# A change to a kernel

A Trainium2 kernel in raw Bass. Each change is traced through the code before it is run; then its result is given, and at the end why.

## The inputs

From the reference program:

~~~python
kernel_name = 'mk_cond_seq_d4_seqx_r8_4514a8'
~~~

The reference program's inputs, by name, type and shape:

~~~text
x: float32 [32, 128, 144]
cond_1152: float32 [32, 144]
L0_cond_w_mod: float32 [144, 864]
L0_cond_b_mod: float32 [864]
L0_cond_w_qkv: float32 [144, 432]
L0_cond_b_qkv: float32 [432]
L0_cond_g_q: float32 [9]
L0_cond_g_k: float32 [9]
L0_cond_w_proj: float32 [144, 144]
L0_cond_b_proj: float32 [144]
L0_cond_w1: float32 [144, 576]
L0_cond_b1: float32 [576]
L0_cond_w2: float32 [576, 144]
L0_cond_b2: float32 [144]
L1_cond_P: float32 [144, 64]
L1_cond_W: float32 [2016, 144]
L1_cond_b: float32 [2016]
L2_cond_W_qkv: float32 [144, 432]
L2_cond_b_qkv: float32 [432]
L2_cond_W_proj: float32 [144, 144]
L2_cond_b_proj: float32 [144]
L2_cond_W_fc1: float32 [144, 576]
L2_cond_b_fc1: float32 [576]
L2_cond_W_fc2: float32 [576, 144]
L2_cond_b_fc2: float32 [144]
L2_cond_W_ada: float32 [144, 864]
L2_cond_b_ada: float32 [864]
L3_cond_w_adaln: float32 [144, 864]
L3_cond_b_adaln: float32 [864]
L3_cond_w_qkv: float32 [144, 432]
L3_cond_b_qkv: float32 [432]
L3_cond_w_proj: float32 [144, 144]
L3_cond_b_proj: float32 [144]
L3_cond_w_gate: float32 [144, 4]
L3_cond_w1: float32 [4, 144, 576]
L3_cond_b1: float32 [4, 576]
L3_cond_w2: float32 [4, 576, 144]
L3_cond_b2: float32 [4, 144]
~~~

## The kernel

This version passes the check below. Parts that the changes do not touch are left out, as marked.

~~~python
from collections import deque
from contextlib import ExitStack
import numpy as np
import concourse.bass as bass
from concourse import mybir
F32 = mybir.dt.float32
F32R = mybir.dt.float32r
BF = mybir.dt.bfloat16
ALU = mybir.AluOpType
ACT = mybir.ActivationFunctionType
AX = mybir.AxisListType
B, T, C, NH, HD, FF, D = 32, 128, 144, 16, 9, 576, 64
G = 4
NG = B // G
# ... lines 15 to 20 left out
NE = {0: 1, 2: 1, 3: 4}
FCOLS = {l: NE[l] * FF + 64 for l in LAY}
NA = len(LAY) * B
# ... lines 24 to 30 stand in the diff
KAT = 548
PIECES = []
for l_, part_, width_ in ((0, "q", 432), (0, "f", FCOLS[0]), (2, "q", 432), (2, "f", FCOLS[2]), (3, "q", 432),
                          (3, "f", FCOLS[3])):
    PIECES += [(l_, part_, c, min(SGC, width_ - c)) for c in range(0, width_, SGC)]
def last_piece(l, part):
    return max(j for j, p in enumerate(PIECES) if p[0] == l and p[1] == part)
# ... lines 38 to 49 left out
def bank_kind(stage):
    if stage in ("s1", "s2"):
        return "S"
# ... lines 53 to 75 stand in the diff
        return p
    def lane(self, n, more=0):
# ... lines 78 to 96 stand in the diff
        return self.lane(cols(o))
# ... lines 98 to 112 stand in the diff
        return self.part(60 + 6.4 * cols(o))
    def bn_stats(self, o, x):
        return self.lane(cols(x))
# ... lines 116 to 127 stand in the diff
def plan(probes, place, ignored):
# ... lines 129 to 147 stand in the diff
    value = {}
    heads = {e: {} for e in engines}
    for e in engines:
        for s in parts[e]:
# ... lines 152 to 158 left out
    idle = {kind: deque(numbers) for kind, numbers in BANKS.items()}
    held, bank, before, last = {}, {}, {}, {}
    doing, running, loaded = {e: None for e in engines}, {e: False for e in engines}, "exp"
# ... lines 162 to 168 stand in the diff
        c = freed_by(*s)
        own = {sem for e in engines for x in (s, c) for p in parts[e].get(x, ()) for sem, _ in p.signals}
        return all(met([x for x in p.waits if x[0] not in own]) for e in ("act", "dve") for p in parts[e].get(c, ()))
    def could(e, s):
        if s[0] in MIXED and mixed[e][0] != s or not met(parts[e][s][0].waits):
# ... lines 174 to 181 left out
    def begin(e):
# ... lines 183 to 193 left out
        if kind:
# ... lines 195 to 197 left out
            else:
                bank[s] = (idle["B"] or idle["S"]).popleft(),
            before[s] = {last[b] for b in bank[s] if b in last}
# ... lines 201 to 207 stand in the diff
            if e == "pe" and gap is None and (idle["S"] or idle["B"]):
                gap = now, (idle["S"] or idle["B"])[-1]
            return
        if e == "pe":
            if gap is not None and doing[e][1] == 0:
                hums = int((now - gap[0] - HUM[1]) / HUM[0] / slow)
                work.append((gap[0], gap[0] + hums * HUM[0] * slow))
                for _ in range(hums):
# ... lines 216 to 221 stand in the diff
        if not met(p.waits):
            return
        ns = p.ns
        if p.table in ("exp", "gelu") and p.table != loaded:
# ... lines 226 to 231 stand in the diff
        count += 1
    def slowness():
        nonlocal slow, window
        while window <= now:
# ... lines 236 to 246 left out
    while events:
        first = min(events)
        events.remove(first)
        now, _, e, signal = first
        if signal:
            value[signal[0]] = value.get(signal[0], 0) + signal[1]
        else:
            s, k = doing[e]
# ... lines 255 to 261 stand in the diff
                doing[e] = None
                if s in todo:
                    todo[s].discard(e)
                    if not todo[s]:
                        for use in held.pop(s, ()):
                            for b in bank[use]:
                                idle["S" if b in BANKS["S"] else "B"].append(b)
                                last[b] = use
        if not events or min(events)[0] > now:
            for e in engines:
# ... lines 272 to 305 stand in the diff
        for hf in range(2):
            put(s + 0.1 * hf, "ma", l, hf)
            put(s + 0.1 * hf + 0.05, "mc", l, hf)
        for k, stage in enumerate(("ms", "mo", "mv")):
# ... lines 310 to 406 left out
        self.engine, self.met = engine, {}
    def wait_ge(self, sem, value):
        if value > self.met.get(sem, 0) or isinstance(self.engine, Probe):
            self.met[sem] = value
            self.engine.wait_ge(SEM[sem], value)
SEM = {}
# ... lines 413 to 415 left out
def at(name, i=0, k=0):
    return name, PER.get(name, 1) * i + k + 1
def program(nc, a, out):
    SEM.clear()
    st = ExitStack()
    with st:
        def sb(name, shape, dt=F32):
            return st.enter_context(nc.sbuf_tensor("s_" + name, shape, dt))
        def pst(name, shape, dt=F32):
            return st.enter_context(nc.psum_tensor("p_" + name, shape, dt))
        X = sb("X", [128, B, C])
        eye = sb("eye", [128, 128])
        ltm = sb("ltm", [128, 64])
        half = sb("half", [128, 32])
        halfp = sb("halfp", [128, 1])
        WQ, WF, wp, packC, packP, w2, b1 = {}, {}, {}, {}, {}, {}, {}
        for l in LAY:
            if l == 2:
# ... lines 434 to 445 stand in the diff
                return early.enter_context(nc.sbuf_tensor("s_" + name, shape, F32))
            SC = eb("SC", [128, NPAIR, 2, D])
            RW1 = [eb(f"RW1{i}", [128, 512]) for i in range(2)]
            RW2 = [eb(f"RW2{i}", [128, 512]) for i in range(2)]
            VR = [eb(f"VR{i}", [32, 512]) for i in range(2)]
            HS = eb("HS", [128, NPAIR, D])
            CS2 = eb("CS2", [128, 32, HD])
            MRS = [eb(f"MRS{i}", [32, 4, 80]) for i in range(2)]
            condT1, condT2 = eb("cT1", [128, B]), eb("cT2", [17, B])
# ... lines 455 to 462 stand in the diff
            ZT, WZ = RW1
            Q2, Q3 = (RW2[i][:, 0:4 * D].rearrange("p (a b) -> p a b", a=4) for i in range(2))
        def split_tiles(name, n, width):
            return tuple(sb(f"{name}{x}{n}", [80 if x == "s" else 128, width], F32R) for x in "hls")
# ... lines 467 to 469 left out
        WF[3], WQ[3] = split_tiles("WF", 3, FCOLS[3]), split_tiles("WQ", 3, 432)
        WF[0], WQ[0] = split_tiles("WF", 0, FCOLS[0]), split_tiles("WQ", 0, 432)
# ... lines 472 to 476 left out
        VA = [sb(f"VA{i}", [128, NH, 32]) for i in range(NVA)]
        KT = [sb(f"KT{i}", [128, 4, 128], F32R) for i in range(NT)]
        QT = [sb(f"QT{i}", [128, 4, 128], F32R) for i in range(NT)]
# ... lines 480 to 492 left out
        XTM = split_tiles("XM", 0, 512)
        FA = (sb("FA1", [128, 256]), sb("FA2", [80, 256]))
        FM = (sb("FM1", [128, 512]), sb("FM2", [80, 512]))
# ... lines 496 to 499 left out
        H = [sb(f"H{i}", [128, 5, 512]) for i in range(2)]
        MA = [CQ[i][:].rearrange("p a b -> p (a b)").rearrange("p (n c) -> p n c", n=2) for i in range(2)]
        rt, rw, rt3 = sb("rt", [128, 8, 16]), sb("rw", [128, 2, 16]), sb("rt3", [128, 2, 64])
# ... lines 503 to 508 left out
        osc = [nc.dram_tensor(f"heads{i}", (128, 512), F32, kind="Internal").ap() for i in range(2)]
# ... lines 510 to 580 left out
        bank = {(s, i): SB[0] if bank_kind(s) == "S" else BK[0] for s, i in place if bank_kind(s)}
# ... lines 582 to 599 left out
        def sync_program(e):
# ... lines 601 to 603 left out
            e.dma_start(eye[:], a["eye"]).then_inc(SEM["d_first"], 16)
            for l in (0,):
                e.dma_start(MODS[l][0][0][:, 0:864], a[f"mod{l}"][0:128]).then_inc(SEM[f"d_mod{l}"], 16)
                e.dma_start(MODS[l][0][1][:, 0:864], a[f"mod{l}"][128:145]).then_inc(SEM[f"d_mod{l}"], 16)
            xr = a["x"].rearrange("b t c -> t b c")
# ... lines 609 to 615 stand in the diff
                    l = i[0]
                    if l == 3:
                        w.wait_ge(*at("mod_mm", 1, 1))
                    e.dma_start(WM[1][0][:, 0:864], a[f"mod{l}"][0:128]).then_inc(SEM[f"d_mod{l}"], 16)
                    e.dma_start(WM[1][1][:, 0:864], a[f"mod{l}"][128:145]).then_inc(SEM[f"d_mod{l}"], 16)
# ... lines 621 to 631 left out
                elif stage == "pk":
                    l, part = i
# ... lines 634 to 642 left out
                elif stage == "wd":
                    j = i[0]
                    l, part, c0, c = PIECES[j]
# ... lines 646 to 670 left out
                elif stage == "od":
# ... lines 672 to 678 left out
                    heads = osc[k].rearrange("(a d) (j x) -> a d j x", a=4, j=2)
# ... lines 680 to 725 left out
            w.wait_ge("out", 16 * NG)
        def gpsimd_program(e):
# ... lines 728 to 734 left out
                w.wait_ge("z_misc", NVA + k + 1)
                e.memset(stack(k, 1)[:, :, 27:29].bitcast(F32), 1.0).then_inc(SEM["z_qk"], 1)
            e.memset(XHA[:], 0.0).then_inc(SEM["z_pool"], 1)
            e.memset(XHM[:], 0.0).then_inc(SEM["z_pool"], 1)
            e.memset(halfp[:], 0.5).then_inc(SEM["z_pool"], 1)
            e.memset(sc[:], 0.0).then_inc(SEM["z_pool"], 1)
            w.wait_ge("d_small", 32)
            def normal_rest(bs, MV, VE, XH, done):
                for k, b in enumerate(bs):
                    e.tensor_scalar(XH[:, k, 128:208].rearrange("p (a c) -> p a c", c=16)[:, 0:5:2, :],
                                    X[:, b, 128:144].unsqueeze(1).to_broadcast([128, 3, 16]), MV[:, k, 0:1], VE[:, 1, k:k + 1],
                                    ALU.subtract, ALU.mult).then_inc(SEM[done], 1)
            for stage, i in steps["pool"]:
                if stage == "ln":
                    u = i[0]
                    w.wait_ge(*at("ln_v", u))
                    e.tensor_tensor(VEA[:, 1, :], VEA[:, 0, :], half[:, 0:2], ALU.pow).then_inc(SEM["ln_p"], 1)
                elif stage == "xh":
                    u = i[0]
                    w.wait_ge(*at("ln_p", u))
                    w.wait_ge("z_pool", 4)
# ... lines 756 to 769 left out
                    e.tensor_tensor(OC[n % 2][0:72, :], OC[n % 2][0:72, :], RB[n % 2][:, :], ALU.mult).then_inc(SEM["ml"], 1)
# ... lines 771 to 781 left out
                    e.tensor_tensor(VEM[:, 1, :], VEM[:, 0, :], half[:, 0:G], ALU.pow).then_inc(SEM["mlp"], 1)
# ... lines 783 to 796 left out
        def scalar_program(e):
# ... lines 798 to 810 left out
            for stage, i in steps["act"]:
# ... lines 812 to 820 left out
                elif stage == "wt":
# ... lines 822 to 824 left out
                    W_ = (WQ if part == "q" else WF)[l]
# ... lines 826 to 897 left out
                elif stage == "ex":
                    n = i[0]
                    w.wait_ge(*at("s2", n))
                    if n >= 2:
                        w.wait_ge(*at("pv", n - 2))
                    elif n == 0:
                        w.wait_ge(*at("mod_mm", 0, 1))
                    e.activation(Pm[n % 2][:, :], bank["s2", i][:, :], ACT.Exp, scale=SCALE).then_inc(SEM["ex"], 1)
                elif stage == "oe":
                    n = i[0]
                    w.wait_ge(*at("pv", n))
                    if n >= 2:
                        w.wait_ge(f"d_ot{n % 2}", 16 * (n // 2))
                    e.copy(OT[n % 2][:], bank["pv", i][:, :]).then_inc(SEM["oe"], 1)
                elif stage == "mxe":
                    m, k = i
                    l, b = LAY[m // NG], G * (m % NG) + k
# ... lines 915 to 922 stand in the diff
                    modulate(l, 2, b, FM[0][:, 128 * k:128 * k + 128], FM[1][:, 128 * k:128 * k + 128], bank["mxt", i],
                             *(("mxe1a", j + 1) if l == 0 else ("mxe1v", j + 1 - B)), "mxe2", j + 1)
                elif stage == "mxs":
                    m = i[0]
# ... lines 927 to 932 stand in the diff
                    e.copy(XTM[2][:, :], FM[1][:, :]).then_inc(SEM["mxsh"], 1)
                elif stage == "rt":
                    m = i[0] - 2 * NG
                    w.wait_ge(*at("rtv", m))
                    w.wait_ge(*at("rtd", m))
                    e.activation(rt[:, 3, :], rt[:, 2, :], ACT.Exp).then_inc(SEM["rta"], 1)
                elif stage == "ue":
# ... lines 940 to 942 left out
                    w.wait_ge(*at("up", k, c))
# ... lines 944 to 959 left out
                elif stage == "rz":
# ... lines 961 to 965 left out
                    e.copy(ZT[:, :], bank["ru", i][:, :]).then_inc(SEM["rz"], 1)
                elif stage == "rw":
# ... lines 968 to 971 left out
                    for t in range(2):
                        half_of = lambda x: x[64 * t:64 * t + 64, :].rearrange("p (a b) -> p a b", a=4)[:, t:4:2, :]
                        ins = e.copy(half_of(WZ), half_of(bank["rr", i]))
                    ins.then_inc(SEM["rw"], 1)
# ... lines 976 to 981 stand in the diff
                    e.activation(JS[:, 0:C - k], bank["qb", i][0:64, 0:C - k], ACT.Square, accum_out=sc[:, 0:1]).then_inc(SEM["qc"], 1)
                elif stage == "qv":
                    w.wait_ge(*at("wyt", 0))
                    e.copy(V1[:, :], bank["qv", i][:, 0:64])
                    e.copy(V2[:, :], bank["qv", i][0:16, 64:128]).then_inc(SEM["wya"], 1)
                elif stage == "qx":
                    w.wait_ge(*at("wyt", 2 + 2 * i[0]))
                    e.copy(YB[:, 0, :], bank["qx", i][0:64, 0:64]).then_inc(SEM["wya"], 1)
                elif stage == "qw":
                    w.wait_ge(*at("wyt", 14))
                    e.mul(YB[:, :, :], bank["qw", i][0:64, 0:64].unsqueeze(1).to_broadcast([64, 2, D]), -1.0).then_inc(SEM["wya"], 1)
                elif stage == "qu":
# ... lines 994 to 1000 stand in the diff
                    if n >= 2:
                        w.wait_ge(f"d_vr{n % 2}", 16 * (n // 2))
                    e.copy(VR[n % 2][:, :], bank["e1", i][0:32, :]).then_inc(SEM["e1c"], 1)
                elif stage == "e5":
                    n = i[0]
                    w.wait_ge(*at("e5", n))
                    e.mul(HS[:, 4 * n:4 * n + 4, :], bank["e5", i][:, 0:256].rearrange("p (a b) -> p a b", a=4), -1.0).then_inc(
                        SEM["e5a"], 1)
                elif stage == "sq":
                    k, n = i
                    w.wait_ge(*at("sq", k, n))
                    bv = bank["sq", i][:, :].rearrange("p (a b) -> p a b", a=4)
                    e.mul(SC[:, 4 * n:4 * n + 4, 1, :], bv[:, :, 0:64], -2.0).then_inc(SEM["sqc"], 1)
        def vector_program(e):
            w = Waits(e)
            chain = [0]
            def link(ins):
                chain[0] += 1
                ins.then_inc(SEM["dseq"], 1)
            def after():
# ... lines 1021 to 1026 stand in the diff
                link(e.memset(t[:], 0.0))
                after()
                link(e.memset(t[:, 0:4:2, 16:49:32], 1.0))
            link(e.memset(sT2[:], 1.0))
            w.wait_ge("sil_a", 2)
            for k, (cT, ex, sT, n) in enumerate(((condT1, ex1, sT1, 128), (condT2, ex2, sT2, 16))):
# ... lines 1033 to 1036 left out
                e.tensor_tensor(sT[0:n, :], ex[0:n, :], cT[0:n, :], ALU.mult).then_inc(SEM["sil"], 1)
# ... lines 1038 to 1049 left out
            for stage, i in steps["dve"]:
                if stage == "ms":
# ... lines 1052 to 1058 left out
                    for q, kind in enumerate((SH_A, SC_A, SH_M, SC_M)):
                        ins = e.tensor_copy(mrs[:, q, :].rearrange("p (a c) -> p a c", c=16)[:, 0:5:2, :],
# ... lines 1061 to 1076 left out
                elif stage == "wc":
# ... lines 1078 to 1082 left out
                    for n, d in ((128, SG), (80, SGS)):
# ... lines 1084 to 1090 left out
                        ins = e.tensor_tensor(v, v, s.unsqueeze(2).to_broadcast([n, NH, HD]), ALU.subtract)
# ... lines 1092 to 1095 left out
                elif stage == "wl":
                    j = i[0]
                    l, part, c0, c = PIECES[j]
                    k, r = j % NSG, slice(c0, c0 + c)
                    W_ = (WQ if part == "q" else WF)[l]
# ... lines 1101 to 1146 left out
                    e.tensor_scalar(s[:, 2, :], s[:, 0, :], 1.0 / HD, EPS, ALU.mult, ALU.add).then_inc(SEM["n1"], 1)
# ... lines 1148 to 1156 left out
                    e.tensor_tensor(CQ[n % 2][:, 0:NH, :], CQ[n % 2][:, 0:NH, :], gqk[:, 0:NH, :], ALU.mult).then_inc(SEM["n2"], 1)
# ... lines 1158 to 1165 left out
                    e.tensor_tensor(low_parts(n), src, high_parts(n).bitcast(F32), ALU.subtract).then_inc(SEM["r1"], 1)
# ... lines 1167 to 1171 left out
                    e.tensor_copy(QT[n % NT][:], bank["qt", i][:, :].rearrange("p (j t) -> p j t", j=4)).then_inc(
                        SEM["qev"], 1)
# ... lines 1174 to 1178 left out
                    e.tensor_reduce(MX[n % 2][:, :], bank["s1", i][:, :].rearrange("p (h k) -> p h k", h=NH), AX.X, ALU.max,
                                    negate=True).then_inc(SEM["mx"], 1)
# ... lines 1181 to 1188 left out
                    e.tensor_tensor(q[:, NH:2 * NH], f[:, :], q[:, 0:NH].bitcast(F32), ALU.subtract).then_inc(SEM["mq"], 1)
# ... lines 1190 to 1197 left out
                    e.tensor_tensor(GA[n % NGA][:], bank["pj", i][:, 0:C], GA[n % NGA][:], ALU.mult).then_inc(SEM["py"], 1)
# ... lines 1199 to 1207 left out
                elif stage == "mxh":
                    m = i[0]
                    g = m % NG
                    w.wait_ge(*at("mlp", m))
                    w.wait_ge("z_pool", 4)
                    if m:
                        w.wait_ge(*at("mxt", m - 1, G - 1))
                    normal(range(G * g, G * g + G), MVM, VEM, XHM, "mxh")
                elif stage == "mxe" and i[0] >= NG:
                    m, k = i
                    l, b = LAY[m // NG], G * (m % NG) + k
                    w.wait_ge(*at("mxt", m, k))
                    w.wait_ge(*at("mxsh", m - 1))
# ... lines 1221 to 1228 stand in the diff
                    m = i[0]
# ... lines 1230 to 1235 stand in the diff
                        SEM["mxsl"], 1)
                elif stage == "rt":
                    m = i[0] - 2 * NG
                    R = lambda j: rt[:, j, :]
                    R2 = lambda j: rt[:, j, :].rearrange("p (b e) -> p b e", e=4)
                    W2 = rw[:, i[0] % 2, :].rearrange("p (b e) -> p b e", e=4)
                    w.wait_ge(*at("rt", m))
                    e.tensor_copy(R(0), bank["rt", i][:, 0:16]).then_inc(SEM["rtv"], 1)
# ... lines 1244 to 1246 left out
                    e.tensor_tensor(R2(2), R2(0), rt[:, 1, 0:4].unsqueeze(2).to_broadcast([128, 4, 4]), ALU.subtract).then_inc(
# ... lines 1248 to 1271 left out
                elif stage == "de":
# ... lines 1273 to 1278 left out
                        e.tensor_tensor(GM[hf][:], yv, GM[hf][:], ALU.mult).then_inc(SEM["de"], 1)
                    else:
                        w.wait_ge(*at("rtv", m - 2 * NG, 1))
                        w.wait_ge(*at("de", k - 1, hf))
                        for i2 in range(2):
                            s = rw[:, m % 2, 4 * (2 * hf + i2) + x:4 * (2 * hf + i2) + x + 1]
                            if x == 0:
                                ins = e.tensor_scalar(MA[hf][:, i2, :], yv[:, i2, :], s, None, ALU.mult)
                            else:
                                ins = e.scalar_tensor_tensor(MA[hf][:, i2, :], yv[:, i2, :], s, MA[hf][:, i2, :], ALU.mult, ALU.add)
# ... lines 1289 to 1295 left out
                            e.tensor_tensor(GM[hf][:], MA[hf], GM[hf][:], ALU.mult).then_inc(SEM["de"], 1)
                elif stage == "rxe":
# ... lines 1298 to 1301 left out
                    last = [m for m in ROTS if r in ROTS[m]][0]
# ... lines 1303 to 1319 left out
                    e.tensor_scalar(sc[:, 2:3], VS[:, 0:1], 0.0, 2.0, ALU.is_ge, ALU.mult).then_inc(SEM["q1"], 1)
# ... lines 1321 to 1365 left out
                    e.tensor_tensor(HS[:, r, :], HS[:, r, :], bank["e3", i][:, 0:256].rearrange("p (a b) -> p a b", a=4),
                                    ALU.subtract).then_inc(SEM["e3v"], 1)
# ... lines 1368 to 1407 left out
        def tensor_program(e):
# ... lines 1409 to 1414 left out
            def mm_split(o, X_, W_, m, n, swap):
                for j, (x_, w_) in enumerate(((0, 0), (1, 0), (0, 1), (2, 2))):
                    x, y = X_[x_][:, m], W_[w_][:, n]
                    r = e.matmul(o, x if swap else y, y if swap else x, start=(j == 0), stop=(j == 3))
                return r
# ... lines 1420 to 1424 left out
            for stage, i in steps["pe"]:
# ... lines 1426 to 1473 left out
                elif stage == "s1":
# ... lines 1475 to 1478 left out
                    for h in range(NH):
                        j, r = divmod(h, 4)
                        c, q = 512 * r + 128 * j, slice(32 * r, 32 * r + 27)
                        ins = e.matmul(bk[:, c:c + 128], QT[n % NT][q, j, :], KT[n % NT][q, j, :], start=True, stop=True)
# ... lines 1483 to 1488 left out
                elif stage == "s2":
# ... lines 1490 to 1492 left out
                    for h in range(NH):
                        j, r = divmod(h, 4)
                        c, q = 512 * r + 128 * j, slice(32 * r, 32 * r + 29)
                        ins = e.matmul(bk[:, c:c + 128], KT[n % NT][q, j, :], QT[n % NT][q, j, :], start=True, stop=True)
                    ins.then_inc(SEM["s2"], 1)
                elif stage == "pv":
# ... lines 1499 to 1502 left out
                    for h in range(NH):
                        j, r = divmod(h, 4)
                        ins = e.matmul(bk[32 * r:32 * r + 32, 128 * j:128 * j + 128], VA[n % NVA][:, h, :],
                                       Pm[n % 2][:, 512 * r + 128 * j:512 * r + 128 * j + 128], start=True, stop=True)
                    ins.then_inc(SEM["pv"], 1)
                elif stage == "pj":
# ... lines 1509 to 1511 left out
                    w.wait_ge(*at("ml", n))
                    w.wait_ge(f"d_pp{l}", 32)
                    e.matmul(bk[:, 0:C], OC[n % 2][0:72, 0:128], wp[l][0], start=True, stop=False)
                    e.matmul(bk[:, 0:C], OC[n % 2][:, 128:256], wp[l][1], start=False, stop=True).then_inc(SEM["pj"], 1)
                elif stage == "mxt":
                    m, k = i
                    bk = take(stage, i)
                    w.wait_ge(*at("mxh", m, k))
                    w.wait_ge(*at("mxhp", m, k))
                    e.transpose(bk[:, 0:128], XHM[:, k, 0:128], eye[:, :])
                    e.transpose(bk[0:80, 128:256], XHM[:, k, 128:208], eye[:, :]).then_inc(SEM["mxt"], 1)
# ... lines 1523 to 1535 stand in the diff
                    l = LAY[m // NG]
                    n = 128 if c < 4 else 64
                    lo = FF * x + 128 * c
                    bk = take(stage, i)
                    w.wait_ge(*at("mxsl", m))
                    w.wait_ge(*at("wl", last_piece(l, "f")))
                    mm_split(bk[:, :], XTM, WF[l], slice(0, 512), slice(lo, lo + 128), False).then_inc(SEM["up"], 1)
                elif stage == "dn":
# ... lines 1544 to 1548 left out
                    for i2 in range(2):
                        t = 2 * hf + i2
                        for c in range(5):
                            n = 128 if c < 4 else 65
                            ins = e.matmul(bk[:, 256 * i2:256 * i2 + C], H[k % 2][0:n, c, 128 * t:128 * t + 128],
                                           w2[l][0:n, 5 * x + c, :], start=(c == 0), stop=(c == 4))
                    ins.then_inc(SEM["dn"], 1)
                elif stage == "rxt":
# ... lines 1557 to 1560 left out
                    e.transpose(bk[0:16, 128:256], X[:, G * r + k, 128:144], eye[:, :]).then_inc(SEM["rxt"], 1)
                elif stage == "ru":
                    r = i[0]
                    bk = take(stage, i)
                    w.wait_ge(*at("rxe_v", r, G - 1))
# ... lines 1566 to 1572 stand in the diff
                    w.wait_ge(*at("rz", r))
                    w.wait_ge(*at("ef", 3))
                    for k in (0, 2, 1, 3):
                        b = G * r + k
                        q = slice(64 * (b % 2), 64 * (b % 2) + 64)
                        ins = e.matmul(bk[q, 128 * k:128 * k + 128], HS[q, b // 2, :], ZT[q, 128 * k:128 * k + 128], start=True, stop=True)
                    ins.then_inc(SEM["rr"], 1)
                elif stage == "rv":
# ... lines 1581 to 1583 left out
                    for i2 in range(2):
                        k = 2 * i2 + t
                        ins = e.matmul(bk[:, 256 * i2:256 * i2 + C], WZ[64 * t:64 * t + 64, 128 * k:128 * k + 128],
                                       UT[64 * t:64 * t + 64, :], start=True, stop=True)
                    ins.then_inc(SEM["rv"], 1)
                elif stage == "qb":
                    k = i[0]
                    bk = take(stage, i)
# ... lines 1592 to 1598 stand in the diff
                    w.wait_ge(*at("wyd", 0))
                    e.transpose(bk[:, 0:64], T1[:, 0:128], eye[0:64, 0:64])
                    e.transpose(bk[0:16, 64:128], T1[:, 128:C], eye[0:64, 0:64]).then_inc(SEM["wyt"], 1)
                elif stage == "qg":
                    bk = take(stage, i)
                    w.wait_ge(*at("wya", 0))
# ... lines 1605 to 1633 left out
                elif stage == "e3":
# ... lines 1635 to 1638 left out
                    for j in range(4):
                        for t in range(2):
                            q = slice(64 * t, 64 * t + 64)
                            ins = e.matmul(bk[q, 64 * j:64 * j + 64], HS[q, 4 * n + j, :], eye2[q, :], start=True, stop=True)
                    ins.then_inc(SEM["e3"], 1)
                elif stage in ("e5", "e6", "e7"):
# ... lines 1645 to 1652 left out
                    for j in range(4):
                        for t in range(2):
# ... lines 1655 to 1657 left out
                            ins = e.matmul(bk[q, 64 * j:64 * j + 64], left, right, start=True, stop=True)
                    ins.then_inc(SEM[stage], 1)
                elif stage == "sq":
# ... lines 1661 to 1667 left out
                    for j in range(4):
                        for t in range(2):
                            q, p = slice(64 * t, 64 * t + 64), 4 * n + j
                            ins = e.matmul(bk[q, 128 * j:128 * j + 128], SC[q, p, 0, :], SC[q, p, :, :].rearrange("p a b -> p (a b)"),
                                           start=True, stop=True)
                    ins.then_inc(SEM["sq"], 1)
        programs = {"sp": sync_program, "pool": gpsimd_program, "act": scalar_program, "dve": vector_program, "pe": tensor_program}
        probes = {e: Probe(e, place) for e in programs}
        steps = {e: probes[e].walk() for e in programs}
        for e in programs:
            programs[e](probes[e])
        steps, banks, before = plan(probes, place, [id(SEM["dseq"])])
# ... lines 1680 to 1688 left out
def layout(inputs):
# ... lines 1690 to 1693 left out
    def rows(w, b):
        return np.concatenate([w, b[None, :]], 0)
# ... lines 1696 to 1698 left out
    for l, (pre, *ns) in names.items():
        wm, bm, wq, bq, wp, bp, w1, b1, w2, b2 = (g[pre + n] for n in ns)
        a[f"mod{l}"] = rows(wm, bm)
        if l != 3:
# ... lines 1703 to 1719 stand in the diff
        ww[:, 4, 0:64] = w2[:, 512:576]
        ww[:, 4, 64] = b2
        bb = np.zeros((n, 5, 128), f)
        bb[:, 0:4] = b1[:, 0:512].reshape(n, 4, 128)
# ... lines 1724 to 1760 left out
~~~

## The check

Each version is built for the chip and then run in the instruction-level simulator with its race detector on. The run must end, and the outputs must be finite and agree with the reference within bounds. A version can fail by a data race, a semaphore race, a deadlock, NaN or inf, wrong values, a read of memory that it has not written, or a refusal by the build. The simulator fills memory that was never written with NaN and refuses most reads of bytes that still belong to an earlier tile. The race detector takes semaphore waits and drains, with what follows from them, as order. Queue order serves between TensorE's matmuls and transposes, except in the row-tile case below; on another engine it does not order a compute instruction's write after an earlier compute instruction's read, whatever the distance. It also counts as data races, when nothing orders them, two engines on one PSUM bank and 32-partition quadrant, reads included; two matmuls from different row tiles of one tiling mode into one bank and quadrant; and two Pool instructions in which different Q7 cores both read or both write the same 16 partitions, the cores being counted from each operand's start partition. A wait on an engine's compute instruction covers its earlier compute instructions. Most reads of SBUF or PSUM bytes last written under another tensor's name are refused, padding included.

## Change 1, to the kernel above

~~~diff
--- before.py
+++ after.py
@@ -24,7 +24,6 @@
 NM = len(LAY) * NG
 ROTS = {6: (0, 1), 7: (2, 3, 4, 5, 6, 7)}
 X_PART = (0, 1, 2, 2, 3, 3, 3, 3)
-PC = C + 4
 SH_A, SC_A, G_A, SH_M, SC_M, G_M = range(6)
 NQK, NVA, NT = 3, 4, 3
 NGA, NSG = 3, 3
@@ -53,23 +52,25 @@
     return "B" if stage in FREED or stage == "qkv" or stage in IN_PLACE else None
 class Part:
     def __init__(self, waits, ns, table):
-        self.waits, self.ns, self.table, self.signals, self.size = waits, ns, table, [], 0
+        self.waits, self.ns, self.table, self.signals, self.size, self.land, self.tiling = waits, ns, table, [], 0, 0, None
     def then_inc(self, sem, by):
         self.signals.append((id(sem), by))
         return self
+def in_psum(x):
+    return x.space == bass.MemoryType.PSUM
 def cols(x):
     return int(np.prod(x.shape[1:]))
 class Probe:
     def __init__(self, name, steps):
-        self.name, self.steps, self.step, self.pending, self.parts = name, steps, None, [], {}
+        self.name, self.steps, self.step, self.pending, self.parts = name, steps, ("start", ()), [], {}
     def walk(self):
         for self.step in self.steps:
             yield self.step
     def wait_ge(self, sem, value):
         self.pending.append((id(sem), value))
     def part(self, ns, table=None):
-        if self.name == "pe" and self.step not in self.parts:
-            ns += TURN
+        if self.name == "pe":
+            ns = CLOCK * (ns if self.step in self.parts else ns + TURN)
         p = Part(self.pending, ns, table)
         self.pending = []
         self.parts.setdefault(self.step, []).append(p)
@@ -78,19 +79,30 @@
         base, each = {"dve": (75, 1.04), "act": (80, 0.78), "pool": (200, 2.05)}[self.name]
         return self.part(base + more + each * n)
     def matmul(self, o, x, y, start, stop):
-        n = cols(y)
+        k, m, n = x.shape[0], cols(x), cols(y)
+        tiling = tuple(next(s for s in (32, 64, 128) if z <= s) for z in (k, m))
         if y.dtype != F32:
-            return self.part(15 + 0.43 * n if x.shape[0] > 32 else 36)
-        if n <= 16:
-            return self.part(300)
-        return self.part(65 if cols(x) == 32 and x.shape[0] == 128 and n == 128 else 150 if x.shape[0] == 64 and n <= 128 else 8 + 1.67 * n)
+            ns = max(60, 8 + 0.43 * n) if k > 32 else 30
+        elif n <= 16:
+            ns = 220
+        elif tiling == (128, 32) and n == 128:
+            ns = 56
+        elif tiling == (64, 64):
+            ns = 14 + 0.79 * n
+        else:
+            ns = 16 + (1.58 if n <= 256 else 1.76) * n
+        p = self.part(ns)
+        p.tiling = tiling
+        return p
     def transpose(self, o, x, y):
-        return self.part(115)
+        p = self.part(109 if x.shape[0] == 128 else 50)
+        p.tiling = 128, 128
+        return p
     def activation(self, o, x, func, bias=0.0, scale=1.0, accum_out=None):
-        more = {ACT.Exp: 50, ACT.Gelu_apprx_tanh: 110, ACT.Identity: 175, ACT.Square: 50 if accum_out is None else 250}[func]
+        more = {ACT.Exp: 95, ACT.Gelu_apprx_tanh: 110, ACT.Identity: 175, ACT.Square: 50 if accum_out is None else 90}[func]
         return self.part(80 + more + 0.78 * cols(o), {ACT.Exp: "exp", ACT.Gelu_apprx_tanh: "gelu"}.get(func))
     def copy(self, o, x):
-        return self.lane(cols(o))
+        return self.lane(cols(o), 0 if in_psum(x) else 25)
     def mul(self, o, x, s):
         return self.lane(cols(o))
     def memset(self, o, v):
@@ -98,15 +110,17 @@
     def tensor_copy(self, o, x):
         return self.lane(cols(o))
     def tensor_tensor(self, o, x, y, op):
-        return self.part(400 + 157 * cols(o)) if op == ALU.pow else self.lane(cols(o))
+        if op == ALU.pow:
+            return self.part(400 + 157 * cols(o))
+        return self.lane(cols(o), (110 if cols(o) >= 128 and len(o.shape) < 4 else 0) + SHARED if self.name == "dve" and not (in_psum(x) or in_psum(y)) else 0)
     def tensor_scalar(self, o, x, s1, s2, op0, op1=None):
         if self.name == "pool":
             return self.part(460 + 1.55 * cols(o))
-        return self.lane(cols(o), 0 if isinstance(s1, float) or cols(o) < 32 else 80)
+        return self.lane(cols(o), 0 if isinstance(s1, float) or cols(o) < 32 else 110 if in_psum(x) else 45 + SHARED)
     def scalar_tensor_tensor(self, o, x, s, y, op0, op1):
-        return self.lane(cols(o), 55)
+        return self.lane(cols(o), (0 if cols(o) < 32 else 55) + (0 if in_psum(x) else SHARED))
     def tensor_tensor_reduce(self, o, x, y, s, z, op0, op1, acc):
-        return self.lane(cols(x), 150)
+        return self.lane(cols(x), 20 + SHARED)
     def tensor_reduce(self, o, x, axis, op, negate=False):
         return self.lane(cols(x))
     def reciprocal(self, o, x):
@@ -116,12 +130,16 @@
     def bn_aggr(self, o, x):
         return self.lane(cols(o))
     def dma_start(self, o, x):
-        p = self.part(550, "dma")
+        ns, land = ISSUE.get(self.step and self.step[0], (480, 1900))
+        p = self.part(ns, "dma")
+        p.land = land
         p.size = 4 * int(np.prod(o.shape))
         return p
-MIXED = ("rt",)
-HOP = {"pe": 240, "act": 145, "dve": 130, "pool": 100, "sp": 60}
-LAND, LOAD, TURN = 2000, 1300, 60
+SHARED = 75
+MIXED = ("start", "rt")
+HOP = {"pe": 200, "act": 145, "dve": 115, "pool": 100, "sp": 60}
+LOAD, TURN, SWITCH, CLOCK = 1300, 20, 92, 1.02
+ISSUE = {"md": (600, 1700), "od": (640, 1800), "oc": (670, 1800), "oa": (435, 1700), "ob": (565, 1200), "ga": (490, 2000)}
 RATE = 170
 WINDOW, SLOW_BELOW, FAST_ABOVE = 3413, 0.6, 0.95
 HUM = 220, 250
@@ -129,19 +147,19 @@
     engines = list(probes)
     made, maker, total, parts = set(), {}, {}, {}
     for e in engines:
-        parts[e] = {s: p for s, p in probes[e].parts.items() if s is not None}
+        parts[e] = dict(probes[e].parts)
         for s, ps in parts[e].items():
-            for p in ps:
+            for k, p in enumerate(ps):
                 for sem, by in p.signals:
                     made.add(sem)
                     for v in range(total.get(sem, 0) + 1, total.get(sem, 0) + by + 1):
-                        maker[sem, v] = e, s
+                        maker[sem, v] = e, s, k
                     total[sem] = total.get(sem, 0) + by
     for e in engines:
         for s, ps in parts[e].items():
             for k, p in enumerate(ps):
-                own = [x for x in p.waits if x[0] in ignored or maker.get(x) == (e, s)]
-                p.ns += HOP[e] if own else 0
+                own = [x for x in p.waits if x[0] in ignored or maker.get(x, ())[:2] == (e, s)]
+                p.ns += HOP[e] if any(maker[x] == (e, s, k - 1) for x in own) else 0
                 p.waits = [x for x in p.waits if x[0] in made and x not in own]
                 if k and s[0] not in MIXED:
                     ps[0].waits, p.waits = ps[0].waits + p.waits, []
@@ -162,7 +180,7 @@
     lists = {e: [] for e in engines}
     events, count, now = [], 0, 0.0
     work, slow, window = deque(), 2, WINDOW
-    gap, queue = None, 0.0
+    gap, queue, tiling = None, 0.0, (128, 128)
     def met(waits):
         return all(value.get(sem, 0) >= v for sem, v in waits)
     def reader_ready(s):
@@ -201,7 +219,7 @@
             held.setdefault(s if s[0] in IN_PLACE else freed_by(*s), []).append(s)
         return True
     def advance(e):
-        nonlocal count, loaded, gap
+        nonlocal count, loaded, gap, tiling
         if running[e]:
             return
         if doing[e] is None and not begin(e):
@@ -216,6 +234,7 @@
                     use = "hum", (len(lists[e]),)
                     lists[e].insert(-1, use)
                     bank[use], before[use] = (gap[1],), {last[gap[1]]} if gap[1] in last else set()
+                    tiling = 128, 128
             gap = None
         s, k = doing[e]
         p = parts[e][s][k]
@@ -226,6 +245,8 @@
             ns, loaded = ns + LOAD, p.table
         running[e] = True
         if e == "pe":
+            if p.tiling != tiling:
+                ns, tiling = ns + SWITCH, p.tiling
             ns *= slowness()
             work.append((now, now + ns))
         events.append((now + ns, count, e, None))
@@ -255,7 +276,7 @@
             if e == "sp":
                 queue = max(queue, now) + parts[e][s][k].size / RATE
             for x in parts[e][s][k].signals:
-                events.append(((queue + LAND if e == "sp" else now + HOP[e]), count, e, x))
+                events.append(((queue + parts[e][s][k].land if e == "sp" else now + HOP[e]), count, e, x))
                 count += 1
             running[e], doing[e] = False, (s, k + 1)
             if k + 1 == len(parts[e][s]):
@@ -272,34 +293,35 @@
                 advance(e)
     assert not any(q for e in engines for q in heads[e].values()), [(e, doing[e]) for e in engines]
     return lists, bank, before
-PAIR = {"ln": (-0.532, -4.5, -3.695), "xh": (-2.082, -2.01, -1.412), "xt0": (-1.81, -2.707, -1.788),
-        "xe0": (-4.094, -1.996, -1.319), "xt1": (-1.671, -1.391, -1.23), "xe1": (-2.407, -1.57, -1.033),
-        "xs": (-1.447, -0.303, -2.117)}
-TILE = {"qkv": (-0.963, -0.805, -0.291), "v": (-1.16, -1.224, -0.166), "n1": (-0.807, 0.422, 2.831), "n2": (0.04, 0.646, 2.34),
-        "h1": (-0.786, -1.298, -1.456), "r1": (0.229, -0.682, 0.195), "qt": (0.392, 0.278, 0.427), "qe": (-0.826, 1.257, 3.991),
-        "kt": (0.504, 0.324, 0.677), "ke": (0.789, 1.319, 2.067), "mq": (1.069, 0.994, 0.933), "mt": (1.161, 0.613, 0.011),
-        "me": (1.591, 1.901, 1.791), "pv": (1.821, 1.2, 1.256), "oe": (2.14, 1.069, 2.182), "ga": (0.566, -1.954, -1.276),
-        "pj": (2.985, 2.372, 3.641), "py": (2.974, 2.247, 4.026), "s1": (0.403, -0.307, 0.906), "mx": (1.103, -0.357, 1.299),
-        "s2": (1.224, 0.617, 1.88), "ex": (2.309, -0.429, 1.681), "md": (2.56, 0.255, 4.285), "oa": (3.781, 0.055, 1.37),
-        "od": (0.057, 1.798, 8.513), "on": (2.403, 2.81, 4.507), "ob": (2.953, 1.864, 5.18), "oc": (1.147, -1.337, 5.66),
-        "ml": (3.086, 5.556, 6.546)}
-GROUP = {"mln": (0.172, -1.978, -2.319), "mxh": (1.294, -1.583, -4.225), "mxt": (0.859, 0.981, -1.147),
-         "mxe": (2.715, -3.057, -5.838), "mxs": (-1.551, -7.211, -10.413), "rt": (-4.872, -2.488, -4.82)}
-EXPERT = {"up": (1.833, -1.922, 1.472), "ue": (0.273, -6.472, -0.107), "gm": (-2.945, 3.789, 4.115), "dn": (2.272, 4.306, 3.75),
-          "de": (3.727, -1.411, -1.839)}
-STEP = {"mxt": (0.65, 0.514, 0.755), "up": (0.023, 0.247, 0.1), "dn": (1.064, 1.174, 0.575), "expert": (1.474, 3.691, 1.001)}
-START = {"layer 2": 4.58, "layer 3": 4.976, "mlp": (2.596, 2.57, 3.872), "mlp last": (1.868, 3.811, 4.587),
-         "mlp step": (4.102, 2.543, 1.811), "rot": 3.421, "rot step": 0.716, "qr": -0.164, "qr step": 0.498, "e1": -5.601,
-         "e1 step": 0.406, "e2": -1.283, "e3": -0.472, "e5": 3.029, "e6": 3.747, "sq": 6.964, "sq step": 1.438, "q1": 0.854,
-         "q2": -0.532, "switch": -3.107, "lend": 0.035, "mod 0": -9.453, "mod 2": 1.999, "mod 3": 3.086, "gates": 0.694,
-         "piece": 0.44, "wq 0": -8.89, "wf 0": 0.584, "wf step": 0.401, "wq 2": 6.474, "wf 2": 2.302, "wq 3": 1.533, "x": -7.888,
-         "x step": 0.566}
+PAIR = {"ln": (0.429, -5.376, -5.88), "xh": (-0.832, 0.455, -0.509), "xt0": (-2.21, -2.131, -1.898),
+        "xe0": (-3.817, -1.815, -2.62), "xt1": (-1.542, -0.979, -1.311), "xe1": (-3.628, -1.456, -1.516),
+        "xs": (-1.284, 0.667, 0.126)}
+TILE = {"qkv": (-1.019, -0.832, -0.474), "v": (-1.45, -0.752, -0.179), "n1": (-0.728, 5.275, 6.294), "n2": (-0.217, 7.487, 2.722),
+        "h1": (-0.684, -0.6, -1.782), "r1": (-0.789, 0.075, -0.872), "qt": (0.516, 0.911, 0.023), "qe": (-0.252, 3.967, 5.694),
+        "kt": (0.668, 0.932, 0.036), "ke": (0.929, 1.864, 1.361), "mq": (0.803, 1.409, 1.149), "mt": (1.109, 1.181, 0.1),
+        "me": (1.825, 1.618, 1.531), "pv": (1.953, 1.858, 0.672), "oe": (2.306, 2.393, 3.268), "ga": (3.763, -1.218, -1.69),
+        "pj": (2.903, 2.771, 3.18), "py": (2.924, -1.648, 4.842), "s1": (0.632, 0.257, 0.63), "mx": (0.974, -0.137, -1.016),
+        "s2": (1.191, 1.049, 1.175), "ex": (2.539, -0.348, 2.438), "md": (1.177, 0.794, 5.293), "oa": (1.262, 1.067, 6.529),
+        "od": (-3.359, 2.77, 11.607), "on": (1.297, 3.297, 1.614), "ob": (2.863, 1.643, 9.298), "oc": (2.154, 2.404, 6.152),
+        "ml": (3.092, -1.308, 0.216)}
+GROUP = {"mln": (-0.13, -0.293, -0.409), "mxh": (1.126, 2.005, 5.59), "mxt": (0.548, 0.863, 0.204), "mxe": (1.53, -0.169, 2.429),
+         "mxs": (-18.957, -23.907, -24.958), "rt": (-0.319, -5.379, -16.212)}
+EXPERT = {"up": (1.983, 1.129, 0.782), "ue": (-10.319, -1.578, 2.548), "gm": (-7.351, 1.479, 0.224), "dn": (2.012, 4.312, 2.697),
+          "de": (3.251, 0.524, -0.281)}
+STEP = {"mxt": (0.562, 0.403, 0.05), "up": (0.009, 0.135, 0.117), "dn": (1.231, 1.835, 0.408), "expert": (4.119, 4.875, 1.004)}
+START = {"layer 2": 4.516, "layer 3": 5.263, "mlp": (2.6, 2.66, 3.915), "mlp last": (0.191, 4.088, 4.486),
+         "mlp step": (4.101, 3.27, 3.274), "rot": 3.465, "rot step": 0.724, "qr": -0.204, "qr step": 0.498, "e1": -4.678,
+         "e1 step": 1.216, "e2": 5.354, "e3": 0.355, "e5": 0.383, "e6": 2.541, "sq": 6.986, "sq step": 1.399, "q1": 0.933,
+         "q2": -1.836, "switch": -3.884, "lend": -0.006, "mod 0": -1.924, "mod 2": 1.908, "mod 3": 3.366, "gates": 0.045,
+         "piece": 0.542, "wq 0": -8.456, "wf 0": -0.486, "wf step": 0.716, "wq 2": 8.084, "wf 2": 2.672, "wq 3": 1.387,
+         "x": -9.449, "x step": 0.519}
 def order():
     at = []
     def put(pos, stage, *i):
         at.append((pos, len(at), stage, i))
     def n_pos(n):
         return n + (0.0, START["layer 2"], START["layer 3"])[n // B]
+    put(-99.0, "start")
     for l in LAY:
         s = START[f"mod {l}"]
         put(s - 1.5, "mw", l)
@@ -434,12 +456,11 @@
                 packC[l] = packC[0]
             elif l == 0:
                 packC[l] = sb("pC0", [128, 725])
-            packP[l] = (sb(f"pP1{l}", [128, PC]), sb(f"pP2{l}", [73, PC]))
-            wp[l] = packP[l][0][0:72, 0:C], packP[l][1][:, 0:C]
+            packP[l] = (sb(f"pP1{l}", [128, C]), sb(f"pP2{l}", [73, C]))
+            wp[l] = packP[l][0][0:72, :], packP[l][1][:, :]
             if l != 3:
                 w2[l] = packC[l][:, 0:720].rearrange("p (k c) -> p k c", c=C)
                 b1[l] = packC[l][:, 720:]
-        wg1, wg2 = packP[3][0][:, C:PC], packP[3][1][0:16, C:PC]
         GO, TB = sb("GO", [64, 6, D]), sb("TB", [64, 2, D])
         with ExitStack() as early:
             def eb(name, shape):
@@ -455,8 +476,9 @@
             ex1, ex2 = eb("ex1", [128, B]), eb("ex2", [16, B])
             sT1, sT2 = eb("sT1", [128, B]), eb("sT2", [17, B])
             eye2, gqk = eb("eye2", [128, 64]), eb("gqk", [128, 32, HD])
-            U1, U2, UT = eb("U1", [128, 128]), eb("U2", [16, 128]), eb("UT", [128, C])
-            T1, SH, TAU, WY = eb("T1", [64, C]), eb("SH", [64, D]), eb("TAU", [64, D]), eb("WY", [64, 8, D])
+            U1, U2, UT = eb("U1", [128, 128]), eb("U2", [80, 128]), eb("UT", [128, C])
+            TF, SH, TAU, WY = eb("T1", [128, C]), eb("SH", [64, D]), eb("TAU", [64, D]), eb("WY", [64, 8, D])
+            T1 = TF[0:64, :]
             VS, sc, JK, JS, JW = eb("VS", [64, C]), eb("scq", [64, 16]), eb("JK", [64, C]), eb("JS", [64, C]), eb("JW", [128, 16])
             V1, V2, YB = eb("V1", [128, D]), eb("V2", [16, D]), eb("YB", [64, 2, D])
             WE = eb("WM1", [128, 864]), eb("WM2", [17, 864])
@@ -609,7 +631,7 @@
             e.dma_start(X[:, 0:G, :], xr[:, 0:G, :]).then_inc(SEM["d_x0"], 16)
             e.dma_start(half[:], a["half"]).then_inc(SEM["d_small"], 16)
             e.dma_start(gqk[:], a["gqk"].rearrange("a (h d) -> a h d", d=HD).to_broadcast([128, 32, HD])).then_inc(SEM["d_small"], 16)
-            e.dma_start(T1[:], a["qr"]).then_inc(SEM["d_qr"], 16)
+            e.dma_start(T1, a["qr"]).then_inc(SEM["d_qr"], 16)
             e.dma_start(WY[:], a["wy"].rearrange("p (a b) -> p a b", a=8)).then_inc(SEM["d_qr"], 16)
             for stage, i in steps["sp"]:
                 if stage == "mw" and i[0]:
@@ -915,8 +937,6 @@
                     w.wait_ge(*at("mxt", m, k))
                     if m:
                         w.wait_ge(*at("mxsl", m - 1))
-                    if m > 2 * NG:
-                        w.wait_ge(*at("rt", m - 1 - 2 * NG))
                     if m - 1 in ROTS:
                         w.wait_ge(*at("ru", ROTS[m - 1][-1]))
                     j = G * m + k
@@ -927,6 +947,8 @@
                     j = G * m + G
                     if m:
                         w.wait_ge(*at("up", HIDX[m, 0] - 1, 4))
+                    if m > 2 * NG:
+                        w.wait_ge(*at("rt", m - 1 - 2 * NG))
                     w.wait_ge(*(("mxe1a", j) if m < NG else ("mxe1v", j - B)))
                     e.copy(XTM[0][:, :], FM[0][:, :]).then_inc(SEM["mxsh"], 1)
                     w.wait_ge("mxe2", j)
@@ -976,6 +998,7 @@
                 elif stage == "qc":
                     k = i[0]
                     w.wait_ge(*at("qb", k))
+                    w.wait_ge("z_pool", 4)
                     if k:
                         w.wait_ge(*at("q2a", k - 1))
                     e.copy(VS[:, 0:C - k], bank["qb", i][0:64, 0:C - k]).then_inc(SEM["qc"], 1)
@@ -994,7 +1017,8 @@
                     w.wait_ge(*at("qu"))
                     e.copy(UT[:, :], bank["qu", i][:, 0:C])
                     e.copy(U1[:, :], bank["qu", i][:, C:C + 128])
-                    e.copy(U2[:, :], bank["qu", i][0:16, C + 128:C + 256]).then_inc(SEM["wya"], 1)
+                    w.wait_ge("z_oc", 4)
+                    e.copy(U2[0:16, :], bank["qu", i][0:16, C + 128:C + 256]).then_inc(SEM["wya"], 1)
                 elif stage == "e1":
                     n = i[0]
                     w.wait_ge(*at("e1", n))
@@ -1021,6 +1045,8 @@
                 w.wait_ge("dseq", chain[0])
             for t in OC:
                 e.memset(t[:, :], 1.0).then_inc(SEM["z_oc"], 1)
+            e.memset(TF[64:128, :], 0.0).then_inc(SEM["z_oc"], 1)
+            e.memset(U2[:], 0.0).then_inc(SEM["z_oc"], 1)
             for t in H:
                 e.memset(t[64:128, 4, :], 1.0).then_inc(SEM["z_h"], 1)
             for t in MRS:
@@ -1221,8 +1247,6 @@
                     w.wait_ge(*at("mxsl", m - 1))
                     if m == NG:
                         w.wait_ge(*at("ru", ROTS[m - 1][-1]))
-                    if m > 2 * NG:
-                        w.wait_ge(*at("rt", m - 1 - 2 * NG))
                     e.tensor_scalar(FM[0][:, 128 * k:128 * k + 128], bank["mxt", i][:, 0:128], MT1[l][:, 3, b:b + 1],
                                     MT1[l][:, 2, b:b + 1], ALU.mult, ALU.add).then_inc(SEM["mxe1v"], 1)
                 elif stage == "mxs":
@@ -1230,6 +1254,8 @@
                     w.wait_ge(*at("mxsh", m))
                     if m:
                         w.wait_ge(*at("up", HIDX[m, 0] - 1, 4))
+                    if m > 2 * NG:
+                        w.wait_ge(*at("rt", m - 1 - 2 * NG))
                     link(e.tensor_tensor(XTM[1][:, :], FM[0][:, :], XTM[0][:, :].bitcast(F32), ALU.subtract))
                     w.wait_ge(*at("mxsh", m, 1))
                     e.tensor_tensor(XTM[2][64:80, :], FM[1][64:80, :], XTM[2][64:80, :].bitcast(F32), ALU.subtract).then_inc(
@@ -1523,13 +1549,10 @@
                 elif stage == "rt":
                     m = i[0]
                     bk = take(stage, i)
-                    w.wait_ge("mxe1v", G * m + G - B)
-                    w.wait_ge("mxe2", G * m + G)
-                    w.wait_ge("d_pp3", 32)
+                    w.wait_ge(*at("mxsl", m))
+                    w.wait_ge(*at("wl", last_piece(3, "f")))
                     for k in range(G):
-                        c = slice(128 * k, 128 * k + 128)
-                        e.matmul(bk[:, 4 * k:4 * k + 4], FM[0][:, c], wg1, start=True, stop=False)
-                        ins = e.matmul(bk[:, 4 * k:4 * k + 4], FM[1][0:16, c], wg2, start=False, stop=True)
+                        ins = mm_split(bk[:, 4 * k:4 * k + 4], XTM, WF[3], slice(128 * k, 128 * k + 128), slice(4 * FF, 4 * FF + 4), True)
                     ins.then_inc(SEM["rt"], 1)
                 elif stage == "up":
                     m, x, c = i
@@ -1566,7 +1589,7 @@
                     w.wait_ge(*at("rxe_a", r, G - 1))
                     w.wait_ge(*at("wyd", 8))
                     e.matmul(bk[:, :], U1[:, :], FM[0][:, :], start=True, stop=False)
-                    e.matmul(bk[:, :], U2[:, :], FM[1][0:16, :], start=False, stop=True).then_inc(SEM["ru"], 1)
+                    e.matmul(bk[:, :], U2[:, :], FM[1][:, :], start=False, stop=True).then_inc(SEM["ru"], 1)
                 elif stage == "rr":
                     r = i[0]
                     bk = take(stage, i)
@@ -1592,7 +1615,8 @@
                     w.wait_ge("d_qr", 32)
                     if k:
                         w.wait_ge(*at("q2a", k - 1))
-                    e.matmul(bk[0:64, 0:C - k], eye[0:64, k:k + 1].to_broadcast([64, 64]), T1[:, k:C], start=True, stop=True).then_inc(
+                    w.wait_ge("z_oc", 4)
+                    e.matmul(bk[:, 0:C - k], eye[:, k:k + 1].to_broadcast([128, 128]), TF[:, k:C], start=True, stop=True).then_inc(
                         SEM["qb"], 1)
                 elif stage == "qv":
                     bk = take(stage, i)
@@ -1703,17 +1727,17 @@
             w1, b1, w2, b2 = w1[None], b1[None], w2[None], b2[None]
         n = len(w1)
         z = np.zeros((1, n * FF), f)
-        m = np.concatenate([rows(wq, bq), np.concatenate([w1.transpose(1, 0, 2).reshape(C, n * FF), z], 0),
-                            np.zeros((C + 1, 64), f)], 1)
+        last = np.zeros((C + 1, 64), f)
+        if l == 3:
+            last[0:C, 0:4] = g["L3_cond_w_gate"]
+        m = np.concatenate([rows(wq, bq), np.concatenate([w1.transpose(1, 0, 2).reshape(C, n * FF), z], 0), last], 1)
         ms = np.zeros((80, m.shape[1]), f)
         ms[0:17] = ms[32:49] = m[128:145]
         ms[64:80] = m[128:144]
         a[f"main{l}"], a[f"mains{l}"] = m[0:128], ms
-        gate = np.concatenate([g["L3_cond_w_gate"], np.zeros((1, 4), f)], 0) if l == 3 else np.zeros((C + 1, 4), f)
-        proj = np.zeros((201, C + 4), f)
+        proj = np.zeros((201, C), f)
         heads = wp.reshape(2, 2, 4, HD, C).transpose(1, 0, 2, 3, 4).reshape(2, 72, C)
-        proj[0:72, 0:C], proj[128:201, 0:C] = heads[0], rows(heads[1], bp)
-        proj[0:144, C:] = gate[0:144]
+        proj[0:72], proj[128:201] = heads[0], rows(heads[1], bp)
         a[f"proj{l}"] = proj
         ww = np.zeros((n, 5, 128, C), f)
         ww[:, 0:4] = w2[:, 0:512].reshape(n, 4, 128, C)
~~~

### Trace

1. Hunks in order.
- `PC` removed.
- `Part` gains `land` and `tiling`. `Probe` starts at step `("start", ())` and has new costs. `MIXED`, `HOP`, `ISSUE` and `SWITCH` change.
- `plan` keeps the prelude parts and stores `(e, s, k)` in `maker`. The PE model tracks tiling, and DMA landing is per part.
- The position tables are retuned and `put(-99.0, "start")` is added.
- `packP` becomes `C` wide; `wg1`/`wg2` go.
- `U2` is now [80,128]. `TF` is [128,C] under the name `T1`, with `T1 = TF[0:64, :]`. The `T1` DMA target follows.
- ACT: `mxe` loses its `rt` wait and `mxs` gains it. `qc` waits for `z_pool` 4. `qu` waits for `z_oc` 4 and copies into `U2[0:16]`.
- DVE: two prelude memsets on `z_oc`; `mxe` loses the `rt` wait and `mxs` gains it.
- PE: `rt` uses `mm_split` on `XTM` and `WF[3]`; `ru` takes 80 rows; `qb` takes 128 rows.
- `layout`: the gate moves from `proj` into the last 64 columns of `main3`.

2. Does the prelude step break the planner? `("start", ())` enters the lists of SP, Pool, ACT and DVE, and the printed stage chains have no branch for it, so it emits nothing in the real program. The prelude instructions are still emitted before the loops. `maker[x]` is indexed for every x in `own`. An ignored wait is on `dseq`; the first `after()` follows a `link`, so its value is 1, and `start` is now kept, so value 1 has a maker. `dseq` totals count in insertion order, which is emission order. For non-ignored waits `own` requires a match in `maker`. The printed code gives no KeyError. How `mixed` is built is left out.

3. New cost code: `next(s for s in (32, 64, 128) if z <= s)` needs K and M up to 128. `mm_split` gives 128 or 80 rows and 128 stationary columns; `qb` gives 128 and 128. `TF` rows 0 to 127 make K=128. These fit. `x.space` is an attribute not otherwise printed; nothing shown says that it is missing.

4. Router operands. `FCOLS[3]` = 4·576 + 64 = 2368, and the slice is 2304:2308, inside it. `PIECES` covers the width 2368, so the gate columns are staged and split like the others. With `swap=True` the call is `matmul(o, XTM[..][:, 128k:128k+128], WF[3][..][:, 2304:2308])`: 128 stationary columns, 4 moving, output `bk[:, 4k:4k+4]`. For k=0 these are columns 0:4 and for k=3 columns 12:16. Both operands are `F32R` tiles, the types `up` already passes. `start=True` for k=1 clears the bank's bits after group 0 is finished, so no partial sum is lost; the Trainium skill says that only bits are cleared, not data.

5. Router values. `last[0:C, 0:4]` holds the gate and row 144 is zero, so no bias enters. In the small tile rows 0:17, 32:49 and 64:80 carry the remaining channels, and `XTM[2]` is `FM[1]` with rows 64:80 replaced by the low part, as for `up`. The sum has high·high, low·high, high·low and the tail, close to fp32. Does the change spoil `up`? For x=3, c=4, `lo` = 1728+512 = 2240 and the slice runs to 2368, so output rows 64:128 now hold gate products. There `n = 64`; `dn` uses 65 rows, with row 64 the ones row set by the `H` memset. For x=0, c=4 those rows already held columns 576:640 of the next expert. The copy-out line is left out, but it must already skip nonzero rows there.

6. Router ordering. PE `rt` waits for `mxsl` m, which the last DVE write to `XTM[2]` increments, after waits on both `mxsh` values; the earlier `XTM[1]` subtraction is covered by that DVE wait. The weights: `wl` of `last_piece(3, "f")`, the same wait as `up`. The removed waits (`mxe1v`, `mxe2`, `d_pp3`) guarded FM and `packP`, no longer read here. Next write to `XTM`: at m=2·NG+1=17, ACT `mxs` waits for `rt` index 0 before `XTM[0]`, and its later `XTM[2]` copy follows that wait; DVE `mxs` has its own wait before `XTM[1]`. At m=16 there is no earlier router. At m=23 the wait is index 6.

7. Does `mxe` now overwrite FM early? FM's remaining readers are the two `mxs` halves. ACT and DVE `mxe` both wait for `mxsl` m-1, the final DVE instruction, which follows both ACT copies by `mxsh`. After the rotations, `ru` waits are still there. No reader is unguarded.

8. Could the moved wait make a cycle? `rt` m needs `mxsl` m, and `mxs` m+1 needs `rt` m: a forward chain. The planner simulates the queues with these waits and lays out each list from that run. Closed.

9. `qb`. The stationary operand is `eye[:, k:k+1]` broadcast to [128,128]; the moving one is `TF[:, k:C]`. Rows 64:128 are cleared by the DVE memset. `z_oc` counts one per `OC` tile, indexed `n % 2`, so 2, then `TF` makes 3 and `U2` 4; PE waits for 4. For k=0 the product is row 0 of `T1`; for k=63, row 63; identity rows 64:128 are zero there. The bank's upper half is written but only `[0:64]` is read. The DMA writes rows 0:64 only, disjoint from the memset, and `d_qr` 32 guards it. The `eye` load wait is in left-out PE lines, but `qv` and the other transposes need it too.

10. `ru`. `U2` rows 16:80 are zero from the memset; ACT waits for `z_oc` 4 before overwriting 0:16, so the two writes are ordered. `FM[1][:, :]` now reads rows 16:80. Who wrote them? The rotation transposes fill only 16 rows in PSUM. But `ROTS` has keys 6 and 7, so group m=6 has already written all of `FM[1]`: `mxe` for k=0..3 covers 512 columns, and `e.copy(XTM[2][:, :], FM[1][:, :])` reads all 80 rows. Those are finite values times zero. Could the read race with the `mxe2` writes? They are ACT instructions, and `ru` waits for `rxe_a`; if that is ACT's own semaphore, it covers the earlier ones. The `rxe` body is left out. Afterwards, `mxe` at m=7 and m=8 waits for the last `ru`.

11. `qc` reads into `sc[:, 0:1]` after `z_pool` 4: XHA, XHM, halfp, sc are the four Pool memsets, so the new wait is reachable. The Pool prelude depends on nothing from `qc`.

12. `packP` is `C` wide on both sides: `proj` is (201, C), rows 0:72 and 128:201. `pj` reads 72 and 73 rows. Space falls by 16 bytes for each `packP` tile; `U2` and `TF` keep their free size.

13. Weighing: no fault follows from the printed lines. The riskiest new access is `ru` reading `FM[1]` rows 16:80, closed by the whole-tile `FM[1]` writes of earlier groups and the wait on `rxe_a`. Second is the router reading `XTM`, closed by the waits moved into both `mxs` branches. What remains uncertain is the retuned order meeting an implicit dependence in left-out lines. The forecast is a pass.

Verdict before the run: it passes the check (chance of passing: 83 in 100).

### Result

The version passed the check. It also gave the right result on a Trainium2 chip.

## Why change 1 passed

A near version failed with a data race:

~~~text
RaceCondition: Serialization hazard (Pool instruction with Q7 core 4 writing SBUF partitions 64-79 then Pool instruction with Q7 core 0 writing SBUF partitions 64-79): the earlier instruction is Pool instruction #21 and engine Pool is only synchronized with Pool instructions through #17 when the current instruction issues; two Q7 cores both reading, or both writing, the same 16 SBUF partitions at the same time can corrupt data and hang the Pool engine (seen on trn2 hardware). Make the Pool engine wait for the earlier instruction's completion before it issues the current one.
Earlier instruction:
[cut]
~~~

From that version to this one (the hunks that bear on the fault; 3 others are left out):

~~~diff
--- before.py
+++ after.py
@@ -759,6 +761,4 @@
             e.memset(halfp[:], 0.5).then_inc(SEM["z_pool"], 1)
             e.memset(sc[:], 0.0).then_inc(SEM["z_pool"], 1)
-            e.memset(TF[64:128, :], 0.0).then_inc(SEM["z_pool"], 1)
-            e.memset(U2[:], 0.0).then_inc(SEM["z_pool"], 1)
             w.wait_ge("d_small", 32)
             def normal_rest(bs, MV, VE, XH, done):
@@ -1017,5 +1018,5 @@
                     e.copy(UT[:, :], bank["qu", i][:, 0:C])
                     e.copy(U1[:, :], bank["qu", i][:, C:C + 128])
-                    w.wait_ge("z_pool", 6)
+                    w.wait_ge("z_oc", 4)
                     e.copy(U2[0:16, :], bank["qu", i][0:16, C + 128:C + 256]).then_inc(SEM["wya"], 1)
                 elif stage == "e1":
@@ -1045,4 +1046,6 @@
             for t in OC:
                 e.memset(t[:, :], 1.0).then_inc(SEM["z_oc"], 1)
+            e.memset(TF[64:128, :], 0.0).then_inc(SEM["z_oc"], 1)
+            e.memset(U2[:], 0.0).then_inc(SEM["z_oc"], 1)
             for t in H:
                 e.memset(t[64:128, 4, :], 1.0).then_inc(SEM["z_h"], 1)
@@ -1613,5 +1616,5 @@
                     if k:
                         w.wait_ge(*at("q2a", k - 1))
-                    w.wait_ge("z_pool", 6)
+                    w.wait_ge("z_oc", 4)
                     e.matmul(bk[:, 0:C - k], eye[:, k:k + 1].to_broadcast([128, 128]), TF[:, k:C], start=True, stop=True).then_inc(
                         SEM["qb"], 1)
~~~

The place most likely to break was the zeroing of the new padding. `qb` now reads all 128 rows of `TF` and `ru` reads 80 rows of `U2`, so rows 64:128 and 16:80 must be cleared first.

The near version cleared them on Pool, after `e.memset(halfp[:], 0.5)` and others. A Pool instruction's cores are counted from its operand's start partition. `TF[64:128, :]` starts at 64, so core 0 writes partitions 64-79; a tile starting at 0 has core 4 write them. The message names this: core 4, then core 0, with Pool synchronized only through #17 and the earlier instruction being #21. The part of the message shown does not name the pair. Core 0 on partitions 64-79 means that the later operand starts at 64, as the `TF` memset does and the `U2` memset does not; the earlier one is likely a 128-row memset such as `halfp`. The counting of cores from the start partition is stated under the check, and the hazard in the message.

This version issues both memsets on VectorE: `e.memset(TF[64:128, :], 0.0).then_inc(SEM["z_oc"], 1)` and the one for `U2`. No Pool core is involved. Two `OC` memsets plus these two make `z_oc` 4, and `qb` and `qu` wait with `w.wait_ge("z_oc", 4)`, which orders the clearing before the matmul and before the copy into `U2[0:16]`.

The trace in hindsight. The forecast was right. Steps 9 and 10 decided it: both memsets are followed by waits on `z_oc` 4, which recounts as 2+1+1. Neither step asked why the memsets stand on VectorE, so the start-partition hazard on Pool was missed.

Step 7 is false in "FM's remaining readers are the two `mxs` halves": `ru` also reads `FM[0]` and `FM[1]`. Its conclusion stands, through the `ru` waits. Step 11 is false in "`qc` reads into `sc[:, 0:1]`": that is `accum_out`, a write. Step 5 overstates in "output rows 64:128 now hold gate products": `last[0:C, 0:4]` fills four columns, so only rows 64:68 hold them and rows 68:128 stay zero; its conclusion is not affected.

Steps 2, 5, 9 and 10 leaned on left-out lines (`mixed`, the `up` copy-out, the `eye` wait, `rxe`). The pass settles these doubts in the simulator, and the chip gave the right result.

To carry over. When a padding memset is added on Pool, check each operand's start partition against the neighbouring Pool instructions: a tile starting at 64 and one starting at 0 that reaches past 64 give the same 16 partitions to different cores, which is a hazard when both are read or both are written, unless a wait or an explicit drain separates them.
